# A change to a kernel

A Trainium2 kernel in raw Bass. Each change is traced through the code before it is run; then its result is given, and at the end why.

## The inputs

From the reference program:

~~~python
kernel_name = 'mk_macaron_d1_jaxref_r8_7b8864'
_drawn_inputs = setup_inputs
def setup_inputs(seed: int=0):
    np.random.seed(seed)
    _w = jnp.asarray
    def _L0_attn_setup():
        import jax, jax.numpy as jnp
        import numpy as np
        B, S, E, H, G = (2, 256, 256, 16, 4)
        D = E // H
        key = jax.random.key(seed)
        ks = jax.random.split(key, 7)
        scale = 1.0 / np.sqrt(E)
        x = jax.random.normal(ks[0], (B, S, E), dtype=jnp.float32)
        Wq = jax.random.normal(ks[1], (H, E, D), dtype=jnp.float32) * scale
        bq = jax.random.normal(ks[2], (H, D), dtype=jnp.float32) * 0.02
        Wk = jax.random.normal(ks[3], (G, E, D), dtype=jnp.float32) * scale
        bk = jax.random.normal(ks[4], (G, D), dtype=jnp.float32) * 0.02
        Wv = jax.random.normal(ks[5], (G, E, D), dtype=jnp.float32) * scale
        bv = jax.random.normal(ks[6], (G, D), dtype=jnp.float32) * 0.02
        return {'x': x, 'Wq': Wq, 'bq': bq, 'Wk': Wk, 'bk': bk, 'Wv': Wv, 'bv': bv}
    _L0_attn_in = _L0_attn_setup()
    def _L0_ffn_setup():
        import jax, jax.numpy as jnp
        import numpy as np
        H, I, E = (256, 512, 8)
        B, S = (2, 256)
        key = jax.random.key(seed)
        ks = jax.random.split(key, 5)
        scale = 0.02
        return {'hidden_states': jax.random.normal(ks[0], (B, S, H), dtype=jnp.float32), 'router_w': jax.random.normal(ks[1], (H, E), dtype=jnp.float32) * scale, 'gate_w': jax.random.normal(ks[2], (E, H, I), dtype=jnp.float32) * scale, 'up_w': jax.random.normal(ks[3], (E, H, I), dtype=jnp.float32) * scale, 'down_w': jax.random.normal(ks[4], (E, I, H), dtype=jnp.float32) * scale}
    _L0_ffn_in = _L0_ffn_setup()
    _d = {'L0_attn_x': _L0_attn_in['x'], 'L0_attn_Wq': _L0_attn_in['Wq'], 'L0_attn_bq': _L0_attn_in['bq'], 'L0_attn_Wk': _L0_attn_in['Wk'], 'L0_attn_bk': _L0_attn_in['bk'], 'L0_attn_Wv': _L0_attn_in['Wv'], 'L0_attn_bv': _L0_attn_in['bv'], 'L0_ffn_router_w': _L0_ffn_in['router_w'], 'L0_ffn_gate_w': _L0_ffn_in['gate_w'], 'L0_ffn_up_w': _L0_ffn_in['up_w'], 'L0_ffn_down_w': _L0_ffn_in['down_w']}
    _x0 = _d['L0_attn_x']
    _d['L0_attn_x'] = jax.random.normal(jax.random.fold_in(jax.random.key(seed), 1), (8, 256, 256), dtype=_x0.dtype)
    del _x0
    return _d
def setup_inputs(seed=0):
    import zlib
    import numpy as np
    out = dict(_drawn_inputs(seed))
    spreads = {}
    factors = {'L0_attn_bq': 8.0,
     'L0_attn_bk': 8.0,
     'L0_ffn_router_w': 4.376,
     'L0_ffn_gate_w': 4.08,
     'L0_ffn_up_w': 4.045,
     'L0_ffn_down_w': 4.043}
    for name, (base, spread) in spreads.items():
        noise = np.random.default_rng([zlib.crc32(name.encode()), seed]).standard_normal(out[name].shape)
        drawn = base * np.exp(spread * noise) if base else spread * noise
        out[name] = jnp.asarray(drawn.astype(out[name].dtype))
    for name, factor in factors.items():
        out[name] = (out[name] * factor).astype(out[name].dtype)
    return out
~~~

## The kernel

This version passes the check below. Parts that the changes do not touch are left out, as marked.

~~~python
from contextlib import ExitStack
import concourse.bass as bass
import numpy as np
from concourse import mybir
F32 = mybir.dt.float32
BF16 = mybir.dt.bfloat16
I32 = mybir.dt.int32
ALU = mybir.AluOpType
ACT = mybir.ActivationFunctionType
AX = mybir.AxisListType
P = 128
B, S, H = 8, 256, 256
T = B * S
NT = T // P
C = H // P
TB = S // P
NE, I = 8, 512
IC = I // P
BA = 5
TA = TB * BA
NO = 14
# ... lines 22 to 25 left out
NSB = NE + NO
NS = 2 * NE + NO
WE = 3 * C * I
NH, NG, D = 16, 4, 16
HG = NH // NG
PAD = 2 * T
EPS = 1e-5
RSQRT_MAGIC = float(0x5F3759DF)
NEG = -1e30
Q_PART = (0, 0, 0, 2, 1, 1)
K_PART = (2, 1, 0, 0, 0, 1)
KROWS = len(Q_PART) * D
# ... lines 38 to 48 stand in the diff
CONST_N = sum(CONST.values())
CONSTB = {"identb": P, "before": P, "ones": P, "iota": P, "toks": NT * 2, "mask": HG * P}
# ... lines 51 to 55 left out
def tile_of(p):
    return p if p < MIX or p >= NP else 2 * NE if p == MIX else p - 1
# ... lines 58 to 61 left out
def constants():
# ... lines 63 to 76 left out
    toks = np.zeros((P, NT, 2))
# ... lines 78 to 86 left out
def macaron(nc, x, wq, bq, wkv, bk, bv, router, wall, constf, constb, onerow,
            out):
    with ExitStack() as ctx:
        def sb(name, shape, dt=F32):
            return ctx.enter_context(nc.sbuf_tensor(name, shape, dt))
        def sem(name):
            return ctx.enter_context(nc.semaphore(name))
        def dram(name, shape, dt=F32):
# ... lines 95 to 100 stand in the diff
        wr = sb("wr", [P, C, NE])
        wrc = sb("wrc", [P, C, NE])
# ... lines 103 to 110 left out
        mv = sb("mv", [P, NT, 2])
        ve = sb("ve", [P, NT])
        hv = sb("hv", [P, NT], I32)
        rs = sb("rs", [P, NT], I32)
# ... lines 115 to 126 stand in the diff
        pos = sb("pos", [P, NT])
        gone = sb("gone", [P, TA])
# ... lines 129 to 142 left out
        rb = sb("rb", [P, NT], BF16)
        J = sb("J", [P, NT, NSB], BF16)
# ... lines 145 to 155 stand in the diff
                  ("xnT", (2, C, S)), ("PT", (2, 3 * 512)))
        area = sb("area", [P, full + sum(int(np.prod(d)) for _, d in shapes)])
# ... lines 158 to 179 left out
        xs, used = part(used, 2, H)
# ... lines 181 to 183 left out
        xg, used = part((QB - 1) * NH * S // 2, XG, H)
# ... lines 185 to 197 left out
        J1 = PTf[:, 0:NT * NV * NSB // 2].bitcast(BF16).rearrange("p (t k j) -> p t k j", t=NT, k=NV)
# ... lines 199 to 201 left out
        bank = [ctx.enter_context(nc.psum_tensor(f"bank{i}", [P, 512], F32)) for i in range(8)]
# ... lines 203 to 205 left out
        def cstb(name):
            return cb[:, CONSTB_AT[name]:CONSTB_AT[name] + CONSTB[name]]
        ident, identb = cst("ident"), cstb("identb")
        rsf = rs[:].bitcast(F32)
# ... lines 210 to 213 left out
        s_zero = sem("s_zero")
# ... lines 215 to 223 left out
        s_rs = [sem(f"s_rs{k}") for k in range(3)]
# ... lines 225 to 235 left out
        s_ex = [sem(f"s_ex{l}") for l in range(2)]
        s_oh = [sem(f"s_oh{l}") for l in range(2)]
        s_ra = [sem(f"s_ra{l}") for l in range(2)]
        s_ja = [sem(f"s_ja{l}") for l in range(2)]
# ... lines 240 to 243 left out
        s_jb = [sem(f"s_jb{l}") for l in range(2)]
# ... lines 245 to 247 left out
        f_g = [[sem(f"f_g{l}_{i}") for i in range(XG)] for l in range(2)]
# ... lines 249 to 281 left out
        a_o = sem("a_o")
        a_os = sem("a_os")
# ... lines 284 to 289 stand in the diff
        def tiles(k, i):
            b0, b1 = LN_GROUPS[k][i]
# ... lines 292 to 297 left out
        def ln_stats(k, i, seen):
            t0, t1 = tiles(k, i)
            nc.vector.wait_ge(dve, seen[0])
            for t in range(t0, t1):
                nc.vector.bn_aggr(mv[:, t, :], bn[:, t, :]).then_inc(dve, 1)
# ... lines 303 to 307 left out
            nc.vector.tensor_scalar(rs[:, t0:t1], hv[:, t0:t1], -1.0, RSQRT_MAGIC,
                                    ALU.mult, ALU.add).then_inc(s_st[k], 1)
        def link(ins, seen):
            seen[0] += 1
            ins.then_inc(dve, 1)
            nc.vector.wait_ge(dve, seen[0])
        def mark(ins, seen):
            seen[0] += 1
            ins.then_inc(dve, 1)
# ... lines 317 to 320 left out
        def newton(v, r, n, done, seen, steps=range(3)):
            for step in steps:
# ... lines 323 to 328 left out
                else:
                    last.then_inc(done, 1)
        def newton_dve(v, r, n, done, seen, beside=()):
# ... lines 332 to 348 left out
            last.then_inc(done, 1)
        def ln_newton(k, i, seen, eng=nc.gpsimd):
            t0, t1 = tiles(k, i)
            v, r, n = ve[:, t0:t1], rsf[:, t0:t1], nw[:, t0:t1]
            eng.wait_ge(s_st[k], i + 1)
            if eng is nc.gpsimd:
                newton(v, r, n, s_rs[k], seen)
                return
            beside = [lambda t=t: ln_sums(k, t, seen) for t in range(*tiles(k, i + 1))]
            newton_dve(v, r, n, s_rs[k], seen, beside)
# ... lines 359 to 368 stand in the diff
            nc.vector.wait_ge(s_x[b + 5], 32)
# ... lines 370 to 377 stand in the diff
            for t in round_tiles(b):
                mark(nc.vector.bn_aggr(mv[:, t, :], bn[:, t, :]), seen)
        def round_eps(b, seen):
            nc.vector.wait_ge(dve, seen[0])
            mark(nc.vector.tensor_scalar(of_round(ve[:], b), of_round(mv[:, :, 1], b), EPS, None, ALU.add), seen)
        def round_half(b, seen):
            nc.vector.wait_ge(dve, seen[0])
            mark(nc.vector.tensor_scalar(of_round(hv[:], b), of_round(ve[:].bitcast(I32), b), 1, None,
                                         ALU.arith_shift_right), seen)
        def round_guess(b, seen):
            nc.vector.wait_ge(dve, seen[0])
# ... lines 389 to 398 stand in the diff
            round_stats_done(b, seen)
            round_aggr(b, seen)
            round_eps(b, seen)
            round_half(b, seen)
            round_guess(b, seen)
        def ln_apply(b, eng=nc.vector, which=range(TB)):
            done, n = (s_rs[1], 1 + (b >= 1) + (b >= 4)) if b < 5 else (s_rs[2], b - 4)
            eng.wait_ge(done, n)
            if b >= 2:
                eng.wait_ge(s_xp[1], b - 1)
                eng.wait_ge(s_xn, TB * b)
            for i in which:
                t = TB * b + i
                eng.tensor_scalar(xn[:, b % 2, i, :], xt[:, t, :], mv[:, t, 0:1], rsf[:, t:t + 1],
                                  ALU.subtract, ALU.mult).then_inc(s_xn, 1)
        def ln_transpose(k, b, ps):
            if k == 0:
                nc.tensor.wait_ge(s_x[b], 16)
            elif k == 1:
                nc.tensor.wait_ge(s_xn, TB * (b + 1))
            else:
                nc.tensor.wait_ge(a_x3, NG * (b + 1))
            src = xn[:, b % 2] if k == 1 else xt[:, TB * b:TB * b + TB]
            o = ps[:].rearrange("p (c s) -> p c s", c=C)
            for i in range(TB):
                for c in range(C):
                    last = nc.tensor.transpose(o[:, c, i * P:(i + 1) * P],
                                               src[:, i, c * P:(c + 1) * P], ident)
            last.then_inc(s_xp[k], 1)
        def ln_evacuate(k, b, ps):
            nc.scalar.wait_ge(s_xp[k], b + 1)
            dst = xnT[:, b % 2] if k < 2 else xnrT[:]
            nc.scalar.copy(dst, ps[:].rearrange("p (c s) -> p c s", c=C)).then_inc(s_xs[k], 1)
# ... lines 432 to 438 left out
        def centre_dve():
            v = nc.vector
            v.wait_ge(s_wc, 1)
            v.tensor_tensor(wrc[:], wr[:], bank[5][:, 0:NE].unsqueeze(1).to_broadcast([P, C, NE]),
                            ALU.subtract).then_inc(s_wc, 1)
# ... lines 444 to 457 left out
        def logits_turn(phase):
            pe = nc.tensor
            t0, t1 = PHASE_TILES[phase]
            pe.wait_ge(s_lt, t1 // TB)
            for t in range(t0, t1):
                last = pe.transpose(bank[4][:, t * NE:(t + 1) * NE], lgT[:, t * P:(t + 1) * P], ident[0:NE, 0:NE])
            last.then_inc(s_lp[0], t1 // TB - t0 // TB)
# ... lines 465 to 472 left out
        def logits_copy(b, ps):
            a = nc.scalar
            a.wait_ge(s_lp[1], b + 1)
            a.copy(lg[:, TB * b:TB * b + TB], ps[:, 0:TB * NE].rearrange("p (t e) -> p t e", e=NE)).then_inc(s_ls, 1)
        def route_scale(l, phase):
            v = nc.vector
            t0, t1 = PHASE_TILES[phase]
            if l == 0:
                v.wait_ge(s_lp[0], t1 // TB)
                v.wait_ge(s_rs[0], phase + 1)
# ... lines 483 to 489 stand in the diff
        def route_exp(l, phase):
            a = nc.scalar
            t0, t1 = PHASE_TILES[phase]
            a.wait_ge(s_sg[l], phase + 1)
            a.activation(sg[:, t0:t1], sg[:, t0:t1], ACT.Exp, scale=-1.0).then_inc(s_ex[l], 1)
        def rows_written(eng, phase):
            if phase == 0:
                eng.wait_ge(s_rowa, 16 * BA)
            else:
                eng.wait_ge(s_rowb, 16 * (B - BA))
        def write_rows(eng, b):
# ... lines 501 to 538 stand in the diff
            link(v.tensor_tensor(rg[:, 0:TA], ranks[:, 0:TA * NE].rearrange("p (t e) -> p t e", e=NE),
                                 oh[:, 0:TA], ALU.mult), seen)
            link(v.tensor_reduce(pa[:], rg[:, 0:TA], AX.X, ALU.max), seen)
            mark(v.tensor_copy(rk[:, 0:TA], ranks[:, 0:TA * NE].rearrange("p (t e) -> p t e", e=NE)), seen)
            h = TA // 2
            for t in (0, h):
                v.tensor_tensor(R1[:, t:t + h, :], cstb("iota").unsqueeze(1).to_broadcast([P, h, P]),
                                pa[:, t:t + h].unsqueeze(2).to_broadcast([P, h, P]),
                                ALU.is_equal).then_inc(s_ja[l], 1)
        def slots(l, phase, seen, ps):
            v = nc.vector
# ... lines 550 to 567 stand in the diff
            v.wait_ge(dve, seen[0])
            mark(v.tensor_tensor(na[:, 1, :], ranks[:, P + NE:P + 2 * NE], na[:, 0, :], ALU.add), seen)
            mark(v.tensor_tensor(rk[:, TA:NT], ranks[:, TA * NE:P].rearrange("p (t e) -> p t e", e=NE),
                                 na[:, 0, :].unsqueeze(1).to_broadcast([P, NT - TA, NE]), ALU.add), seen)
            link(v.tensor_scalar(bt[:, 3, :], na[:, 0, :], float(P), None, ALU.min), seen)
            link(v.tensor_tensor(rem[:, 0, :], na[:, 1, :], bt[:, 3, :], ALU.subtract), seen)
            mark(v.tensor_tensor(bt[:, 2, :], cst("base"), bt[:, 3, :], ALU.subtract), seen)
            lower = cst("lower").rearrange("p (e f) -> p e f", e=NE)
            link(v.tensor_scalar(no[:], rem[:, 0, :], float(P), float(SUB - 1 - P), ALU.max, ALU.add), seen)
            link(v.tensor_scalar(no[:], no[:], SUB.bit_length() - 1, None, ALU.arith_shift_right), seen)
            link(v.tensor_tensor(lw[:], no[:].unsqueeze(1).to_broadcast([P, NE, NE]), lower, ALU.mult), seen)
            link(v.tensor_reduce(bt[:, 0, :], lw[:], AX.X, ALU.add), seen)
# ... lines 580 to 584 left out
            link(v.tensor_tensor(bt[:, 5, :], bt[:, 5, :], bt[:, 4, :], ALU.subtract), seen)
            link(v.scalar_tensor_tensor(out=rem[:, 1, :], in0=bt[:, 5, :], scalar=-float(SUB), in1=rem[:, 0, :],
                                        op0=ALU.mult, op1=ALU.add), seen)
            link(v.tensor_scalar(tl[:], rem[:, 1, :], float(P), -1.0, ALU.max, ALU.add), seen)
            link(v.tensor_scalar(tl[:], tl[:], P.bit_length() - 1, None, ALU.arith_shift_right), seen)
            mark(v.scalar_tensor_tensor(out=bt[:, 6, :], in0=bt[:, 5, :], scalar=float(SUB), in1=cst("end"),
                                        op0=ALU.mult, op1=ALU.add), seen)
            mark(v.tensor_tensor(bt[:, 7, :], bt[:, 5, :], bt[:, 0, :], ALU.add), seen)
            link(v.tensor_tensor(lw[:], tl[:].unsqueeze(1).to_broadcast([P, NE, NE]), lower, ALU.mult), seen)
            mark(v.tensor_scalar(bt[:, 7, :], bt[:, 7, :], -float(SUB), float(P), ALU.mult, ALU.add), seen)
            link(v.tensor_reduce(bt[:, 8, :], lw[:], AX.X, ALU.add), seen)
# ... lines 596 to 601 stand in the diff
            link(v.tensor_tensor(rg[:], rk[:], by_expert(cst("end")), ALU.is_ge), seen)
            mark(v.tensor_tensor(sg[:], rk[:], by_expert(bt[:, 6, :]), ALU.is_ge), seen)
            link(v.tensor_tensor(rg[:], rg[:], by_expert(bt[:, 3, :]), ALU.mult), seen)
            link(v.tensor_tensor(rg[:], rg[:], rk[:], ALU.add), seen)
            link(v.tensor_tensor(sg[:], sg[:], by_expert(bt[:, 7, :]), ALU.mult), seen)
            link(v.tensor_tensor(rg[:], rg[:], sg[:], ALU.add), seen)
            link(v.tensor_tensor(rg[:], rg[:], oh[:], ALU.mult), seen)
            mark(v.tensor_scalar(gone[:], pa[:], float(P), -float(P * NS), ALU.is_lt, ALU.mult), seen)
            link(v.tensor_reduce(pos[:], rg[:], AX.X, ALU.add), seen)
            link(v.tensor_tensor(pos[:, 0:TA], pos[:, 0:TA], gone[:], ALU.add), seen)
# ... lines 612 to 616 left out
        def rest_onehots(l):
            v = nc.vector
            v.tensor_tensor(J[:], jt[:].unsqueeze(2).to_broadcast([P, NT, NSB]),
                            cst("srow")[:, 0:NSB].unsqueeze(1).to_broadcast([P, NT, NSB]),
                            ALU.is_equal).then_inc(s_jj[l], 1)
            h = NT // 2
            for t in (0, h):
                v.tensor_tensor(R1[:, t:t + h, :], cstb("iota").unsqueeze(1).to_broadcast([P, h, P]),
                                rb[:, t:t + h].unsqueeze(2).to_broadcast([P, h, P]),
                                ALU.is_equal).then_inc(s_jb[l], 1)
# ... lines 627 to 637 stand in the diff
                                 cst("srow")[:, 0:NQ].unsqueeze(2).to_broadcast([P, NQ, NE]), ALU.is_le), seen)
            link(v.tensor_reduce(ef4[:, 0, :], eq4[:], AX.X, ALU.add), seen)
            link(v.tensor_scalar(ef4[:, 1, :], ef4[:, 0, :], float(NE - 1), float(P), ALU.min, ALU.mult), seen)
            v.tensor_scalar(widx[:], ef4[:, 1, :], cst("prow"), None, ALU.add).then_inc(s_us[l], 1)
            n = NO - 1
            link(v.tensor_tensor(eg[:], bt[0:1, 4, :].unsqueeze(1).to_broadcast([1, n, NE]),
                                 cst("srow")[0:1, 0:n].unsqueeze(2).to_broadcast([1, n, NE]), ALU.is_le), seen)
            link(v.tensor_reduce(ef[:, 0, :], eg[:], AX.X, ALU.add), seen)
            link(v.tensor_scalar(ef[:, 1, :], ef[:, 0, :], float(NE - 1), float(WE), ALU.min, ALU.mult), seen)
            v.tensor_copy(eoff[:, 0:n], ef[:, 1, :]).then_inc(s_us[l], 1)
            v.tensor_copy(eoff[:, n:n + 1], bt[0:1, 4, NE - 1:NE]).then_inc(s_us[l], 1)
        def warm(n=WARM, ps=bank[3]):
            for i in range(n):
                nc.tensor.matmul(ps[:], identb, cstb("mask"), start=True, stop=True)
        def first_ranks_pe(l, ranks, counts):
            pe = nc.tensor
            pe.wait_ge(s_oh[l], 1)
# ... lines 655 to 658 left out
            for s in range(1, TA):
                last = pe.matmul(ranks[:, s * NE:n], cstb("ones"), o2[:, 0:n - s * NE],
                                 start=False, stop=(s == TA - 1))
            last.then_inc(s_ra[l], 1)
        def first_counts_pe(ps):
            for t in range(TA):
                nc.tensor.matmul(ps[:, NV * NE:NV * NE + NE], cstb("ones"), oh[:, t, :],
                                 start=(t == 0), stop=(t == TA - 1))
        def first_slots_pe(l, ps):
            pe = nc.tensor
            for t in range(TA):
                if t == 0:
# ... lines 671 to 678 stand in the diff
            pe.wait_ge(s_oh[l], 2)
            n = (NT - TA) * NE
            o2 = oh[:].rearrange("p t e -> p (t e)")[:, TA * NE:]
            pe.matmul(ranks[:, TA * NE:P], cstb("before"), o2, start=True, stop=False)
            for s in range(1, NT - TA):
                pe.matmul(ranks[:, TA * NE + s * NE:P], cstb("ones"), o2[:, 0:n - s * NE],
                          start=False, stop=(s == NT - TA - 1))
            for t in range(TA, NT):
                last = pe.matmul(ranks[:, P + NE:P + 2 * NE], cstb("ones"), oh[:, t, :],
                                 start=(t == TA), stop=(t == NT - 1))
# ... lines 689 to 699 stand in the diff
            return eng.value_load(eoff[0:1, NO - 1:NO], min_val=0, max_val=NO - 1)
        def gather_from(table, dst, j, done):
            nc.gpsimd.indirect_dma_start(
                dst, None, table, bass.IndirectOffsetOnAxis(ap=gidx[:, bass.ds(j, 1)], axis=0)).then_inc(done, 16)
        def gather(l, j):
# ... lines 705 to 711 stand in the diff
                ffn_out[l], bass.IndirectOffsetOnAxis(ap=sidx[:, bass.ds(t, 1)], axis=0),
                ob[:, j % OB, :], None, bounds_check=T - 1, oob_is_err=False).then_inc(f_s[l][j % OB], 16)
# ... lines 714 to 716 left out
        def scattered(l, n):
            p = nc.gpsimd
# ... lines 719 to 725 stand in the diff
            scatter(l, j - 1)
            if j == 2 * NE + NO:
# ... lines 728 to 735 left out
        def ffn_pool(l, seen):
            p = nc.gpsimd
# ... lines 738 to 748 stand in the diff
                if j == FIRST_B:
# ... lines 750 to 755 stand in the diff
                    gather(l, j + XG - 1)
                if STAGE <= j < STAGE + NQ:
# ... lines 758 to 783 left out
        def ffn_gate_up(l, j, off):
# ... lines 785 to 789 left out
            for m, done in ((0, f_gp), (1, f_up)):
                ps = bank[2 * m + j % 2]
# ... lines 792 to 807 left out
                last.then_inc(done[l], 1)
# ... lines 809 to 846 left out
        def ffn_pe(l):
            pe = nc.tensor
            offs = [(tile_of(j) % NE) * WE for j in range(NP)]
# ... lines 850 to 856 stand in the diff
                if j == MIX:
                    pe.wait_ge(s_sw, 16 * NQ * (l + 1))
                if j == MIX + 1:
                    ffn_transpose_hidden(l, MIX)
                ffn_gate_up(l, j, offs[j])
# ... lines 862 to 875 stand in the diff
            further_pe(l, NP, used, offs[NP - 1])
        def ffn_act(l):
# ... lines 878 to 903 left out
                    with a.Else():
                        copy_hidden(n - 1)
# ... lines 906 to 930 stand in the diff
                if n >= OB:
# ... lines 932 to 938 stand in the diff
                v.wait_ge(f_up[l], n + 1)
                if not mixed(n):
                    if n >= 2:
                        v.wait_ge(f_y[l], n - 1)
                    out = hT[:, n % 2].rearrange("p i s -> p (i s)")
                else:
                    if mixed_before(n) >= 2:
                        v.wait_ge(f_hp[l], mixed_before(n) - 1)
                    out = hh[:, n % 2, :]
                v.tensor_tensor(out, sil[:, n % 2, :], bank[2 + n % 2][:], ALU.mult).then_inc(f_h[l], 1)
            def further(n, used):
# ... lines 950 to 952 left out
                with v.If(used > n - NP):
                    normalise(n)
                    hidden(n)
# ... lines 956 to 959 left out
            for j in range(NP):
                if j == 0:
# ... lines 962 to 986 stand in the diff
            if 0 in halves:
                pe.wait_ge(s_xs[1], b + 1)
            for m in halves:
                for c in range(C):
                    last = pe.matmul(ps[:, m * S:(m + 1) * S], wq_s[:, c, m * P:(m + 1) * P],
# ... lines 992 to 994 left out
        def a_proj_kv(b, ps=bank[6]):
            for c in range(C):
                last = nc.tensor.matmul(ps[:, 0:S], wkv_s[:, c, :], xnT[:, b % 2, c, :],
                                        start=(c == 0), stop=(c == C - 1))
            last.then_inc(a_kv, 1)
        def a_vt_act(b, ps=bank[6]):
# ... lines 1001 to 1004 left out
            a.copy(vT[NG * D:P], ps[NG * D:P, 0:S]).then_inc(a_vt, 1)
        def a_vt_pe(b, ps=bank[6]):
# ... lines 1007 to 1012 left out
        def a_split_act(b, ps=bank[7]):
# ... lines 1014 to 1035 left out
        def a_split_dve(b, ps=bank[6]):
            a_split_k(b, ps)
            a_split_v(b, ps)
        def a_split_k(b, ps=bank[6]):
# ... lines 1040 to 1043 left out
            v.tensor_scalar(k32[:], ps[0:NG * D, 0:S], bk_s[:], None, ALU.add).then_inc(a_k32, 1)
        def a_split_v(b, ps=bank[6]):
            v = nc.vector
            v.wait_ge(a_vp, b + 1)
            v.tensor_tensor(V[:, b % VB, :, :, 0:D],
                            ps[:, S:S + TB * NG * D].rearrange("p (t g d) -> p t g d", t=TB, g=NG),
                            bv_s[:].rearrange("p (g d) -> p g d", g=NG).unsqueeze(1).to_broadcast([P, TB, NG, D]),
                            ALU.add).then_inc(a_v, 1)
        def a_split_dve2(b, v=nc.vector):
# ... lines 1053 to 1055 left out
            v.tensor_tensor(qr[:], q32[:], qp[:, b % 2, 0], ALU.subtract).then_inc(a_qr, 1)
            v.wait_ge(a_qh, 2 * b + 2)
            v.tensor_tensor(kr[:], k32[:], kp[:, b % 2, 0], ALU.subtract).then_inc(a_qr, 1)
        def a_split_dve3(b, v=nc.vector):
            v.wait_ge(a_qm, 2 * b + 1)
            v.tensor_tensor(qp[:, b % 2, 2], qr[:], qp[:, b % 2, 1], ALU.subtract).then_inc(a_ql, 1)
            v.wait_ge(a_qm, 2 * b + 2)
            v.tensor_tensor(kp[:, b % 2, 2], kr[:], kp[:, b % 2, 1], ALU.subtract).then_inc(a_ql, 1)
        def a_stack(sp, b, parts=range(3)):
            r = b % QB
            if b >= QB and 0 in parts:
                sp.wait_ge(a_st, 3 * NG * (b - QB + 1))
            for part in parts:
                ready = (a_qh, a_qm, a_ql)[part]
                sp.wait_ge(ready, 2 * b + 1)
# ... lines 1071 to 1074 left out
                sp.wait_ge(ready, 2 * b + 2)
                third = kp[:, b % 2, part]
                for k in [k for k, q in enumerate(K_PART) if q == part]:
                    sp.dma_start(Ks[k * D:k * D + D, r].rearrange("d g s -> d (g s)"), third).then_inc(a_qs[r], 16)
        def stacks_written(b):
            return 16 * (len(Q_PART) + len(K_PART)) * (b // QB + 1)
        def a_max_row(sp, b):
            r = b % QB
            sp.wait_ge(a_ms, b + 1)
            sp.dma_start(Qs[KROWS:KROWS + 1, r].rearrange("o h s -> o (h s)"), mT[:]).then_inc(a_mq[r], 16)
# ... lines 1085 to 1107 left out
        def a_max_dve(m, u):
# ... lines 1109 to 1113 left out
            if u == 0:
                v.tensor_reduce(mxa[:, b % 2, 0, HG * g:HG * g + HG],
                                o[:].rearrange("p (h k) -> p h k", h=HG), AX.X, ALU.max).then_inc(a_am, 1)
            else:
                h0 = HG * g + 2 * (u - 1)
                v.tensor_reduce(mxa[:, b % 2, 1, h0:h0 + 2],
                                o[:].rearrange("p (h k) -> p h k", h=2), AX.X, ALU.max).then_inc(a_am, 1)
        def a_neg_dve(b):
# ... lines 1122 to 1125 left out
            v.tensor_scalar(nmx[:], mxa[:, b % 2], -1.0, None, ALU.mult).then_inc(a_nm, 1)
# ... lines 1127 to 1193 left out
        def a_heads_pe(n):
            pe = nc.tensor
            pe.wait_ge(a_os, n + 1)
            if n > LATE:
                pe.wait_ge(a_x3, n - 1)
            elif n == LATE:
                pe.wait_ge(a_am, 3 * NG * B)
            elif n >= 1:
                pe.wait_ge(a_x3, n)
# ... lines 1203 to 1214 left out
        def a_heads_add(n, seen):
            b, g = divmod(n, NG)
            nc.vector.wait_ge(dve, seen[0])
            xs = xt[:, TB * b:TB * b + TB, HG * D * g:HG * D * (g + 1)]
            nc.vector.tensor_tensor(xs, xs, at[:], ALU.add).then_inc(a_x3, 1)
# ... lines 1220 to 1223 left out
        def _(sp):
            for b in range(B):
                sp.dma_start(xt[:, TB * b:TB * b + TB, :],
                             x[S * b:S * b + S, :].rearrange("(t p) f -> p t f", p=P)).then_inc(s_x[b], 16)
            def load_expert(e):
                n = WE // 3
                for m in range(3):
                    sp.dma_start(W[:, e * WE + m * n:e * WE + (m + 1) * n],
# ... lines 1232 to 1237 stand in the diff
            for dst, src in ((wq_s[:], wq.rearrange("(c p) e -> p c e", p=P)),
                             (wkv_s[:], wkv.rearrange("(c p) e -> p c e", p=P)),
                             (bq_s[:], bq), (bk_s[:], bk), (bv_s[:], bv)):
                sp.dma_start(dst, src).then_inc(s_aw, 16)
            sp.wait_ge(s_fin[0], 1)
            for b in range(B):
                sp.dma_start(xt[:, TB * b:TB * b + TB, :],
                             x2d[S * b:S * b + S, :].rearrange("(t p) f -> p t f", p=P)).then_inc(s_x[b], 16)
            sp.dma_start(Ks[KROWS:KROWS + 1].rearrange("o r g s -> o (r g s)"), onerow).then_inc(s_one, 16)
            a_stack(sp, 0)
            a_stack(sp, 1)
            a_stack(sp, 2, (0, 1))
            a_max_row(sp, 0)
            a_stack(sp, 2, (2,))
            for b in range(B):
                if b + 1 < B:
# ... lines 1254 to 1259 stand in the diff
            nc.gpsimd.memset(V[:], 0.0).then_inc(s_const, 1)
            p.wait_ge(s_const, 1)
# ... lines 1262 to 1273 left out
            for n in range(NG * B):
# ... lines 1275 to 1281 left out
                if g == 3 and b < B - 3:
                    round_newton(b, seen)
                if n == LATE - 2:
# ... lines 1285 to 1290 stand in the diff
            a.dma_start(cf[:], constf).then_inc(s_cf, 16)
            a.dma_start(wr[:], router.rearrange("(c p) e -> p c e", p=P)).then_inc(s_wr, 16)
            a.dma_start(cb[:], constb).then_inc(s_cb, 16)
            for b in range(BA + 1):
                if b >= 2:
                    a.wait_ge(s_lr, b - 1)
                ln_evacuate(0, b, bank[6 + b % 2])
# ... lines 1298 to 1316 left out
            for n in range(NG * B):
# ... lines 1318 to 1336 left out
                if g == 3 and b >= 1:
                    logits_copy(b - 1, bank[6])
                if n == LATE:
                    route_exp(1, 0)
                if g == 3 and b + 4 < B:
                    ln_evacuate(1, b + 4, bank[6])
            write_rows(a, B - 1)
            ffn_act(1)
        @block.vector
# ... lines 1346 to 1351 stand in the diff
                if t == 1:
                    centre_dve()
# ... lines 1354 to 1358 left out
            route_choice(0, 0, seen)
# ... lines 1360 to 1391 left out
            for n in range(NG * B):
# ... lines 1393 to 1429 left out
                    round_guess(b, seen)
                if n == LATE:
# ... lines 1432 to 1447 stand in the diff
                a_heads_add(n, seen)
            ffn_dve(1, seen)
        @block.tensor
        def _(pe):
            pe.wait_ge(s_zero, 1)
            for i in range(WARM):
                pe.matmul(bank[3][:], R1[:, 0, :], R1[:, 0:4, :].rearrange("p t r -> p (t r)"), start=True, stop=True)
# ... lines 1455 to 1513 left out
            for n in range(NG * B):
# ... lines 1515 to 1544 left out
                if g == 0 and b + 3 < B:
                    if n >= 2:
                        pe.wait_ge(a_x3, n - 1)
# ... lines 1548 to 1596 left out
~~~

## The check

Each version is built for the chip and then run in the instruction-level simulator with its race detector on. The run must end, and the outputs must be finite and agree with the reference within bounds. A version can fail by a data race, a semaphore race, a deadlock, NaN or inf, wrong values, a read of memory that it has not written, or a refusal by the build. The simulator fills memory that was never written with NaN and refuses most reads of bytes that still belong to an earlier tile.

## Change 1, to the kernel above

~~~diff
--- before.py
+++ after.py
@@ -38,11 +38,12 @@
 EARLY = 3
 WARM = 10
 PHASE_TILES = ((0, TA), (TA, NT))
-NV = 11
+NV = 2
 XG, OB, QB, VB = NE, 4, 3, 4
 FIRST_B = 5
 STAGE = 8
-SIDE = (0, 3)
+SIDE = (0, 2)
+FINAL = B - 1
 LATE = NH // 4 * B - 7
 CONST = {"ident": P, "desc": NE, "lower": NE * NE, "srow": NSB, "base": NE, "end": NE, "over": NE, "prow": 1}
 CONST_AT = dict(zip(CONST, np.cumsum([0] + list(CONST.values())[:-1]).tolist()))
@@ -95,6 +96,7 @@
             return nc.dram_tensor(name, shape, dt).ap()
         rows = dram("rows", (T, H))
         x2d = dram("x2d", (T, H))
+        stats = [dram(f"stats{l}", (T, 4)) for l in range(2)]
         ffn_out = [x2d, out]
         W = sb("W", [P, NE * WE])
         xnrT = sb("xnrT", [P, C, S])
@@ -115,12 +117,11 @@
         nw = sb("nw", [P, NT])
         lg = sb("lg", [P, NT, NE])
         sg = sb("sg", [P, NT, NE])
-        pay = sb("pay", [P, NT, 3])
+        pay = sb("pay", [P, NT, 4])
+        mx = sb("mx", [P, NT])
         eq = sb("eq", [P, NT, NE])
         pm = sb("pm", [P, NT])
         oh = sb("oh", [P, NT, NE], BF16)
-        pr = sb("pr", [P, NT, 3])
-        vals = sb("vals", [P, NT, NV], BF16)
         rk = sb("rk", [P, NT, NE])
         rg = sb("rg", [P, NT, NE])
         pa = sb("pa", [P, TA], BF16)
@@ -145,11 +146,9 @@
         R1 = sb("R1", [P, NT, P], BF16)
         JV = sb("JV", [P, 2 * 3 * S], BF16)
         V1 = JV[:, 0:TA * NV * NE].rearrange("p (t k e) -> p t k e", t=TA, k=NV)
-        sl = sb("sl", [P, NV, NSB])
-        tf = sb("tf", [P, NSB])
         sidx = sb("sidx", [P, NS], I32)
         gidx = sb("gidx", [P, NS], I32)
-        ms = sb("ms", [P, 3, NS])
+        ms = sb("ms", [P, NS, 4])
         half = QB * NH * S // 2
         full = QB * (NH + NG) * S // 2
         shapes = (("xt", (NT, H)), ("q32", (2, S)), ("qr", (2, S)), ("qp", (2, 3, S)), ("xn", (2, TB, H)),
@@ -284,6 +283,8 @@
         a_ot = sem("a_ot")
         a_x3 = sem("a_x3")
         s_sw = sem("s_sw")
+        s_py = sem("s_py")
+        s_pt = sem("s_pt")
         s_fin = [sem(f"s_fin{l}") for l in range(2)]
         block = ctx.enter_context(nc.Block())
         LN_GROUPS = (((0, BA), (BA, B)), ((0, 1), (1, 4), (4, 5)))
@@ -359,10 +360,14 @@
         def of_round(a, b):
             a = a.rearrange("p (b t) -> p b t", t=TB)
             lo, hi = max(b - 1, 0), b + 5
+            if b == FINAL:
+                return a[:, B - 2:B]
             if b == 0:
                 return a[:, hi:hi + 1]
             return a[:, lo:hi + 1:hi - lo] if hi < B else a[:, lo:lo + 1]
         def round_tiles(b):
+            if b == FINAL:
+                return range(TB * (B - 2), NT)
             return ([TB * (b - 1) + i for i in range(TB)] if b >= 1 else []) + \
                    ([TB * (b + 5) + i for i in range(TB)] if b + 5 < B else [])
         def round_stats_next(b, seen):
@@ -370,8 +375,8 @@
             for t in range(TB * (b + 5), TB * (b + 6)):
                 mark(nc.vector.bn_stats(bn[:, t, :], xt[:, t, :]), seen)
         def round_stats_done(b, seen):
-            nc.vector.wait_ge(a_x3, NG * b)
-            for t in range(TB * (b - 1), TB * b):
+            nc.vector.wait_ge(a_x3, NG * B if b == FINAL else NG * b)
+            for t in range(TB * (b - 1), NT if b == FINAL else TB * b):
                 mark(nc.vector.bn_stats(bn[:, t, :], xt[:, t, :]), seen)
         def round_aggr(b, seen):
             nc.vector.wait_ge(dve, seen[0])
@@ -389,10 +394,10 @@
             nc.vector.tensor_scalar(of_round(rs[:], b), of_round(hv[:], b), -1.0, RSQRT_MAGIC,
                                     ALU.mult, ALU.add).then_inc(s_st[2], 1)
         def round_last(seen):
-            round_stats(B, seen)
-            round_newton(B, seen)
+            round_stats(FINAL, seen)
+            round_newton(FINAL, seen)
         def round_newton(b, seen, *part):
-            eng, steps = (nc.vector, newton_dve) if b == B else (nc.gpsimd, newton)
+            eng, steps = (nc.vector, newton_dve) if b == FINAL else (nc.gpsimd, newton)
             eng.wait_ge(s_st[2], b + 1)
             steps(of_round(ve[:], b), of_round(rsf, b), of_round(nw[:], b), s_rs[2], seen, *part)
         def round_stats(b, seen):
@@ -483,7 +488,7 @@
                 raw = bank[4][:, t0 * NE:t1 * NE].rearrange("p (t e) -> p t e", e=NE)
             else:
                 v.wait_ge(s_ls, t1 // TB)
-                v.wait_ge(s_rs[2], t1 // TB + 1)
+                v.wait_ge(s_rs[2], (t1 // TB + 1, FINAL + 1)[phase])
                 raw = lg[:, t0:t1]
             v.tensor_tensor(sg[:, t0:t1], raw, rsf[:, t0:t1].unsqueeze(2).to_broadcast([P, t1 - t0, NE]),
                             ALU.mult).then_inc(s_sg[l], 1)
@@ -501,38 +506,35 @@
             eng.wait_ge(a_x3, NG * (b + 1))
             eng.dma_start(rows[S * b:S * b + S, :].rearrange("(t p) f -> p t f", p=P),
                           xt[:, TB * b:TB * b + TB, :]).then_inc(s_rowa if b < BA else s_rowb, 16)
-        def route_choice(l, phase, seen, parts=(0, 1, 2)):
+        def route_choice(l, phase, seen):
             v = nc.vector
             t0, t1 = PHASE_TILES[phase]
             n = t1 - t0
-            sgt, eqt, pmt, payt, prt, valst = (a[:, t0:t1] for a in (sg, eq, pm, pay, pr, vals))
-            mxt = payt[:, :, 0]
+            sgt, eqt, pmt, payt, mxt = (a[:, t0:t1] for a in (sg, eq, pm, pay, mx))
             desc = cst("desc").unsqueeze(1).to_broadcast([P, n, NE])
-            if 0 in parts:
-                mark(v.tensor_copy(payt[:, :, 1], mv[:, t0:t1, 0]), seen)
-                mark(v.tensor_copy(payt[:, :, 2], rsf[:, t0:t1]), seen)
-                v.wait_ge(s_ex[l], phase + 1)
-                link(v.tensor_scalar(sgt, sgt, 1.0, None, ALU.add), seen)
-                link(v.reciprocal(sgt, sgt), seen)
-                link(v.tensor_reduce(mxt, sgt, AX.X, ALU.max), seen)
-            if 1 in parts:
-                link(v.tensor_tensor(eqt, sgt, mxt.unsqueeze(2).to_broadcast([P, n, NE]), ALU.is_equal), seen)
-                link(v.tensor_tensor(eqt, eqt, desc, ALU.mult), seen)
-                link(v.tensor_reduce(pmt, eqt, AX.X, ALU.max), seen)
-                v.tensor_tensor(oh[:, t0:t1], desc, pmt.unsqueeze(2).to_broadcast([P, n, NE]),
-                                ALU.is_equal).then_inc(s_oh[l], 1)
-            if 2 in parts:
-                mark(v.tensor_copy(valst[:, :, 0:2], cstb("toks").rearrange("p (t k) -> p t k", k=2)[:, t0:t1]), seen)
-                link(v.tensor_copy(valst[:, :, 2:5], payt), seen)
-                link(v.tensor_tensor(prt, payt, valst[:, :, 2:5], ALU.subtract), seen)
-                link(v.tensor_copy(valst[:, :, 5:8], prt), seen)
-                mark(v.tensor_tensor(valst[:, :, 8:11], prt, valst[:, :, 5:8], ALU.subtract), seen)
+            mark(v.tensor_copy(payt[:, :, 1], mv[:, t0:t1, 0]), seen)
+            mark(v.tensor_copy(payt[:, :, 2], rsf[:, t0:t1]), seen)
+            v.wait_ge(s_ex[l], phase + 1)
+            link(v.tensor_scalar(sgt, sgt, 1.0, None, ALU.add), seen)
+            link(v.reciprocal(sgt, sgt), seen)
+            link(v.tensor_reduce(mxt, sgt, AX.X, ALU.max), seen)
+            v.tensor_scalar(payt[:, :, 0], mxt, 0.5, None, ALU.mult).then_inc(s_py, 1)
+            link(v.tensor_tensor(eqt, sgt, mxt.unsqueeze(2).to_broadcast([P, n, NE]), ALU.is_equal), seen)
+            link(v.tensor_tensor(eqt, eqt, desc, ALU.mult), seen)
+            link(v.tensor_reduce(pmt, eqt, AX.X, ALU.max), seen)
+            v.tensor_tensor(oh[:, t0:t1], desc, pmt.unsqueeze(2).to_broadcast([P, n, NE]),
+                            ALU.is_equal).then_inc(s_oh[l], 1)
+        def write_stats(eng, l, phase):
+            t0, t1 = PHASE_TILES[phase]
+            eng.wait_ge(s_py, 2 * l + phase + 1)
+            eng.dma_start(stats[l][P * t0:P * t1, :].rearrange("(t p) k -> p t k", p=P),
+                          pay[:, t0:t1, :]).then_inc(s_pt, 16)
+        toks = cstb("toks").rearrange("p (t k) -> p t k", k=NV)
         def first_values(l, seen):
             v = nc.vector
-            v.wait_ge(dve, seen[0])
             v.wait_ge(s_oh[l], 1)
             v.tensor_tensor(V1, oh[:, 0:TA].unsqueeze(2).to_broadcast([P, TA, NV, NE]),
-                            vals[:, 0:TA].unsqueeze(3).to_broadcast([P, TA, NV, NE]), ALU.mult).then_inc(s_ja[l], 1)
+                            toks[:, 0:TA].unsqueeze(3).to_broadcast([P, TA, NV, NE]), ALU.mult).then_inc(s_ja[l], 1)
         def first_ranks(l, seen, ranks):
             v = nc.vector
             v.wait_ge(s_ra[l], 1)
@@ -550,18 +552,11 @@
             j0, n = ((0, NE), (NE, NSB))[phase]
             done = (s_ia, s_ib)[phase][l]
             v.wait_ge((s_sa, s_sb)[phase][l], 1)
-            link(v.tensor_copy(sl[:, :, 0:n], ps[:, 0:NV * n].rearrange("p (k j) -> p k j", k=NV)), seen)
-            link(v.scalar_tensor_tensor(out=tf[:, 0:n], in0=sl[:, 0, 0:n], scalar=float(PAD), in1=sl[:, 1, 0:n],
-                                        op0=ALU.add, op1=ALU.add), seen)
-            v.tensor_scalar(gidx[:, j0:j0 + n], tf[:, 0:n], float((TA * P, T)[phase] - 1), None,
-                            ALU.min).then_inc(done, 1)
-            v.tensor_copy(sidx[:, j0:j0 + n], tf[:, 0:n]).then_inc(done, 1)
-            msj = ms[:, :, j0:j0 + n]
-            link(v.tensor_tensor(msj, sl[:, 2:5, 0:n], sl[:, 5:8, 0:n], ALU.add), seen)
-            link(v.tensor_tensor(msj, msj, sl[:, 8:11, 0:n], ALU.add), seen)
+            v.tensor_scalar(gidx[:, j0:j0 + n], ps[:, 0:n], float(PAD), float((TA * P, T)[phase] - 1),
+                            ALU.add, ALU.min).then_inc(done, 1)
+            v.tensor_scalar(sidx[:, j0:j0 + n], ps[:, 0:n], float(PAD), None, ALU.add).then_inc(done, 1)
             if phase == 0:
                 mark(v.tensor_copy(na[:, 0, :], ps[:, NV * NE:NV * NE + NE]), seen)
-            link(v.tensor_scalar(msj[:, 0], msj[:, 0], 0.5, None, ALU.mult), seen)
         def rest_places(l, seen, ranks):
             v = nc.vector
             v.wait_ge(s_nb[l], 1)
@@ -596,6 +591,8 @@
             mark(v.tensor_tensor(bt[:, 4, :], bt[:, 8, :], tl[:], ALU.add), seen)
             link(v.scalar_tensor_tensor(out=bt[:, 7, :], in0=bt[:, 8, :], scalar=float(P), in1=bt[:, 7, :],
                                         op0=ALU.mult, op1=ALU.add), seen)
+        def rest_positions(l, seen):
+            v = nc.vector
             def by_expert(a):
                 return a.unsqueeze(1).to_broadcast([P, NT, NE])
             link(v.tensor_tensor(rk[:], rk[:], by_expert(bt[:, 2, :]), ALU.add), seen)
@@ -627,11 +624,8 @@
         def rest_values(l):
             v = nc.vector
             v.wait_ge(s_jj[l], 1)
-            h = NT // 2
-            for t in (0, h):
-                v.tensor_tensor(J1[:, t:t + h], J[:, t:t + h].unsqueeze(2).to_broadcast([P, h, NV, NSB]),
-                                vals[:, t:t + h].unsqueeze(3).to_broadcast([P, h, NV, NSB]),
-                                ALU.mult).then_inc(s_jb[l], 1)
+            v.tensor_tensor(J1, J[:].unsqueeze(2).to_broadcast([P, NT, NV, NSB]),
+                            toks.unsqueeze(3).to_broadcast([P, NT, NV, NSB]), ALU.mult).then_inc(s_jb[l], 1)
         def rest_experts(l, seen):
             v = nc.vector
             link(v.tensor_tensor(eq4[:], bt[:, 1, :].unsqueeze(1).to_broadcast([P, NQ, NE]),
@@ -671,8 +665,9 @@
                     pe.wait_ge(s_ja[l], 2)
                 if t == TA // 2:
                     pe.wait_ge(s_ja[l], 3)
-                last = pe.matmul(ps[:, 0:NV * NE], R1[:, t, :], V1[:, t].rearrange("p k e -> p (k e)"),
-                                 start=(t == 0), stop=(t == TA - 1))
+                for k in range(NV):
+                    last = pe.matmul(ps[:, 0:NE], R1[:, t, :], V1[:, t, k],
+                                     start=(t == 0 and k == 0), stop=(t == TA - 1 and k == NV - 1))
             last.then_inc(s_sa[l], 1)
         def rest_ranks_pe(l, ranks):
             pe = nc.tensor
@@ -689,11 +684,11 @@
             last.then_inc(s_nb[l], 1)
         def rest_slots_pe(l, ps):
             pe = nc.tensor
+            pe.wait_ge(s_jb[l], 3)
             for t in range(NT):
-                if t % (NT // 2) == 0:
-                    pe.wait_ge(s_jb[l], 3 + t // (NT // 2))
-                last = pe.matmul(ps[:, 0:NV * NSB], R1[:, t, :], J1[:, t].rearrange("p k j -> p (k j)"),
-                                 start=(t == 0), stop=(t == NT - 1))
+                for k in range(NV):
+                    last = pe.matmul(ps[:, 0:NSB], R1[:, t, :], J1[:, t, k],
+                                     start=(t == 0 and k == 0), stop=(t == NT - 1 and k == NV - 1))
             last.then_inc(s_sb[l], 1)
         def tiles_over(eng, l):
             eng.wait_ge(s_us[l], 3)
@@ -705,7 +700,9 @@
             table = (x, rows)[l]
             if l == 1 and j < NE:
                 table = rows[0:TA * P]
-            gather_from(table, xg[:, j % XG, :], tile_of(j), f_g[l][j % XG])
+            t = tile_of(j)
+            gather_from(table, xg[:, j % XG, :], t, f_g[l][j % XG])
+            gather_from(stats[l][0:TA * P] if j < NE else stats[l], ms[:, t, :], t, f_g[l][j % XG])
         def scatter(l, j):
             t = tile_of(j)
             nc.gpsimd.indirect_dma_start(
@@ -719,7 +716,7 @@
             for j in range(n - OB, n):
                 p.wait_ge(f_s[l][j % OB], 16 * (j // OB + 1))
             if n < 2 * NE + NO:
-                p.wait_ge(f_g[l][n % XG], 16 * (n // XG + 1))
+                p.wait_ge(f_g[l][n % XG], 32 * (n // XG + 1))
         def further_pool(l, j, used):
             p = nc.gpsimd
             p.wait_ge(f_o[l], j)
@@ -738,11 +735,9 @@
             p.wait_ge(s_ia[l], 2)
             if l == 1:
                 rows_written(p, 0)
+            p.wait_ge(s_pt, 32 * l + 16)
             for j in range(XG):
                 gather(l, j)
-            if l == 1:
-                round_newton(B - 2, seen)
-                round_newton(B - 1, seen)
             for j in range(1, NP):
                 p.wait_ge(f_o[l], j)
                 scatter(l, j - 1)
@@ -750,6 +745,7 @@
                     p.wait_ge(s_ib[l], 2)
                     if l == 1:
                         rows_written(p, 1)
+                    p.wait_ge(s_pt, 32 * l + 32)
                     for n in range(NE, FIRST_B + XG - 1):
                         gather(l, n)
                 if FIRST_B <= j and j + XG - 1 <= NP:
@@ -850,7 +846,10 @@
             for j in range(NP):
                 if j == 0:
                     ffn_transpose(l, 0)
-                    warm(3)
+                    if l == 0:
+                        warm(3)
+                    else:
+                        ln_transpose(2, B - 1, bank[4])
                 if l == 0 and j < NE:
                     pe.wait_ge(s_w[j], 48)
                     pe.nop().then_inc(s_pace, 1)
@@ -862,14 +861,12 @@
                 if j + 1 < NP:
                     ffn_transpose(l, j + 1)
                 if l == 1 and j == 0:
-                    ln_transpose(2, B - 1, bank[4])
-                if l == 1 and j == 1:
                     logits(B - 1, bank[7])
                 if j == SIDE[l]:
                     rest_ranks_pe(l, bank[7])
                 if j >= 1:
                     ffn_down(l, j - 1, offs[j - 1])
-                if j == SIDE[l] + 2:
+                if j == SIDE[l] + 3:
                     rest_slots_pe(l, bank[4])
                 if j == MIX - 2:
                     used = tiles_over(pe, l)
@@ -906,25 +903,26 @@
             for j in range(NP):
                 if j == 0:
                     copy_tile(0)
+                    if l == 1:
+                        ln_evacuate(2, B - 1, bank[4])
                 if j == MIX + 1:
                     copy_hidden(MIX)
                 gate(j)
                 if j + 1 < NP:
                     copy_tile(j + 1)
                 if l == 1 and j == 0:
-                    ln_evacuate(2, B - 1, bank[4])
+                    logits_copy(B - 1, bank[7])
                 if l == 1 and j == 1:
-                    logits_copy(B - 1, bank[7])
                     route_exp(1, 1)
             further(NP, tiles_over(a, l))
         def ffn_dve(l, seen):
             v = nc.vector
             def normalise(n):
-                v.wait_ge(f_g[l][n % XG], 16 * (n // XG + 1))
+                v.wait_ge(f_g[l][n % XG], 32 * (n // XG + 1))
                 if n >= 2:
                     v.wait_ge(f_xp[l], n - 1)
                 t = tile_of(n)
-                v.tensor_scalar(xs[:, n % 2, :], xg[:, n % XG, :], ms[:, 1, t:t + 1], ms[:, 2, t:t + 1],
+                v.tensor_scalar(xs[:, n % 2, :], xg[:, n % XG, :], ms[:, t, 1:2], ms[:, t, 2:3],
                                 ALU.subtract, ALU.mult).then_inc(f_xl[l], 1)
             def finish(n):
                 v.wait_ge(f_y[l], n + 1)
@@ -932,7 +930,7 @@
                     v.wait_ge(f_s[l][n % OB], 16 * (n // OB))
                 t = tile_of(n)
                 v.scalar_tensor_tensor(out=ob[:, n % OB, :], in0=bank[6][:, 0:H],
-                                       scalar=ms[:, 0, t:t + 1], in1=xg[:, n % XG, :],
+                                       scalar=ms[:, t, 0:1], in1=xg[:, n % XG, :],
                                        op0=ALU.mult, op1=ALU.add).then_inc(f_o[l], 1)
             def hidden(n):
                 v.wait_ge(f_si[l], n + 1)
@@ -962,25 +960,26 @@
                     normalise(0)
                 if j + 1 < NP:
                     normalise(j + 1)
-                hidden(j)
                 if l == 1 and j == 0:
                     round_last(seen)
                 if l == 1 and j == 1:
                     route_scale(1, 1)
-                if l == 1 and j == 2:
+                hidden(j)
+                if l == 1 and j == 1:
                     route_choice(1, 1, seen)
                 if j == SIDE[l]:
                     rest_places(l, seen, bank[7])
                 if j == SIDE[l] + 1:
+                    rest_positions(l, seen)
+                if j == SIDE[l] + 2:
                     rest_onehots(l)
-                if j == SIDE[l] + 2:
                     rest_values(l)
-                if j == SIDE[l] + 3:
-                    rest_experts(l, seen)
                 if j >= 1:
                     finish(j - 1)
-                if j == SIDE[l] + 2:
+                if j == SIDE[l] + 3:
                     slots(l, 1, seen, bank[4])
+                if j == SIDE[l] + 4:
+                    rest_experts(l, seen)
             further(NP, tiles_over(v, l))
         def a_proj_q(b, ps=bank[7], halves=(0, 1)):
             pe = nc.tensor
@@ -1232,6 +1231,8 @@
                                  wall[e * P:(e + 1) * P, m * n:(m + 1) * n]).then_inc(s_w[e], 16)
             for e in range(EARLY):
                 load_expert(e)
+            write_stats(sp, 0, 0)
+            write_stats(sp, 0, 1)
             for e in range(EARLY, NE):
                 sp.wait_ge(s_pace, e - EARLY + 1)
                 load_expert(e)
@@ -1254,6 +1255,8 @@
                     a_max_row(sp, b + 1)
                 if b + 3 < B:
                     a_stack(sp, b + 3)
+            write_stats(sp, 1, 0)
+            write_stats(sp, 1, 1)
         @block.gpsimd
         def _(p):
             seen = [0]
@@ -1285,6 +1288,8 @@
                     round_newton(B - 3, seen, (0, 1))
                 if n == LATE - 1:
                     round_newton(B - 3, seen, (2,))
+                if LATE + 2 <= n < LATE + 5:
+                    round_newton(B - 2, seen, (n - LATE - 2,))
             ffn_pool(1, seen)
         @block.scalar
         def _(a):
@@ -1346,6 +1351,7 @@
         def _(v):
             seen = [0]
             v.memset(R1[:, 0:4, :], 0.0).then_inc(s_zero, 1)
+            v.memset(pay[:], 0.0).then_inc(s_zero, 1)
             v.memset(avg, 1.0 / H).then_inc(s_avg, 1)
             for t in range(*tiles(0, 0)):
                 ln_sums(0, t, seen)
@@ -1432,16 +1438,13 @@
                     route_scale(1, 0)
                     round_stats(B - 2, seen)
                 if n == LATE + 1:
-                    route_choice(1, 0, seen, (0, 1))
+                    route_choice(1, 0, seen)
                 if n == LATE + 2:
-                    route_choice(1, 0, seen, (2,))
                     first_values(1, seen)
                 if n == LATE + 3:
                     first_ranks(1, seen, bank[4])
                 if n == LATE + 5:
                     slots(1, 0, seen, bank[4][:, P:])
-                if n == LATE + 6:
-                    round_stats(B - 1, seen)
             for n in (NG * B - 2, NG * B - 1):
                 a_heads_sum(n, seen)
                 a_heads_div(n, seen)
~~~

### Trace

1. Hunks in order.
 - Constants: NV 11→2, SIDE (0,2), FINAL = B-1 = 7.
 - DRAM: `stats[l]` (T,4). SBUF: `pay` is 4 wide, `mx` is new, `pr`, `vals`, `sl` and `tf` go, `ms` becomes [P,NS,4].
 - Semaphores `s_py` and `s_pt` are new.
 - Round helpers: the last round becomes 7 and covers batches 6 and 7; `route_scale` phase 1 waits for 8.
 - `route_choice` loses its parts and increments `s_py`; `write_stats` is new; `first_values` reads `toks`.
 - `slots` computes gidx and sidx from PSUM; `rest_places` is split; `rest_values` is one instruction.
 - `first_slots_pe` and `rest_slots_pe` accumulate NV products; the jb wait is 3.
 - `gather` issues two DMAs on `f_g`, with waits of 32; `ffn_pool` waits on `s_pt`.
 - PE, ACT and DVE side work moves among j = 0..6.
 - SP issues four `write_stats`; Pool runs round B-2 in the loop; DVE clears `pay`.

2. Rounds. Round 7 gives `a[:, 6:8]` and tiles 12..15, and `round_stats_done` takes `range(12, 16)` after a_x3 ≥ 32. Round 6 covers batch 5. The `s_st[2]` increments number 8 (rounds 0..7), so round 7 waits for 8. `route_scale(1, 0)` waits for 10//2+1 = 6, rounds 0..5, whose tiles are batches 0..4. `(t1 // TB + 1, FINAL + 1)[1]` = 8 newtons. LATE = 25, so Pool runs round 6 steps 0, 1, 2 at n = 27, 28, 29. The body of `newton` is partly left out, but `else: last.then_inc(done, 1)` closes the last step. Counts agree.

3. `pay`. `memset(pay)` is followed on the same engine by the column copies. `link` waits on later DVE instructions, and the Trainium skill's TensorE page describes DVE as strict FIFO, so columns 1, 2 and 3 are in place when column 0 increments `s_py`. The added `s_zero` increment comes second; PE's `wait_ge(s_zero, 1)` is met by the R1 memset. No unwritten byte reaches the DMA.

4. Slot sums. V1 is [P,10,2,8]; PE adds `V1[:, t, k]` for k = 0, 1 into `ps[:, 0:8]`, start only at (0,0), stop only at (9,1). Counts sit at columns 16..23. `start` clears bits and not data, so finished counts survive. Empty slots sum to 0, so `sidx` = PAD = 4096, beyond T-1 and dropped by `bounds_check`; gidx is clipped to 1279 or 2047. `tensor_scalar` with a PSUM input, immediates and an SBUF int32 output is legal. `s_ja` order: values 1, R1 halves 2 and 3, matching the PE waits.

5. rest_slots: `pe.wait_ge(s_jb[l], 3)`: `rest_onehots` gives 2 and `rest_values` the third. J1 takes 16·2·22/2 = 352 floats of PTf, smaller than before.

6. Does the moved side work deadlock in layer 1? PE j=0: transpose(0), `ln_transpose(2, 7, bank[4])`, gate_up(0), transpose(1), `logits(7)`. ACT: copy_tile(0), evacuate, gate(0), copy_tile(1), logits_copy. DVE: normalise(0), normalise(1), round_last, hidden(0). Then DVE j=1: normalise(2), route_scale, hidden(1), route_choice; ACT reaches route_exp after copy_tile(2), which needs normalise(2), already issued. PE's rest_ranks at j=2 waits for s_oh 2, given at DVE j=1. One-hots and values run at DVE j=4, rest_slots at PE j=5, slots at DVE j=5. Pool at j=5 waits f_o 5, finish(4), which precedes `slots`; normalise(8) comes only at j=7. No cycle appears. Bank 4: `a_x3` = 32 comes from DVE after its slots(1,0) read.

7. `f_g`: each tile adds 2·16; waits are 32·(n//8+1), one slot per semaphore, both DMAs inside the total. `ms[:, t, :]` has all 128 rows written because gidx is clipped into the table, and `stats[l][0:TA*P]` holds phase 0 only.

8. `s_pt`. One semaphore takes four DMAs of 16. Which increments can meet each wait? Pool, layer 0: `p.wait_ge(s_pt, 32 * l + 16)` = 16, then 32; layer 1: 48, then 64. On SP, `write_stats(sp, 0, 0)` is followed directly by `write_stats(sp, 0, 1)`. Between them stands only `eng.wait_ge(s_py, 2)`; SP never waits on `s_pt`.

9. Is the second DMA of layer 0 held until Pool has passed 16? It needs `s_py` = 2, given by `route_choice(0, 1)`. In `ffn_dve` the only choice is under `if l == 1 and j == 1`. The layer 0 call lies in the left-out stretch after `route_choice(0, 0, seen)`, before `ffn_dve(0)`. DVE's first wait on a gather is `normalise(0)` in `ffn_dve`. So nothing printed makes phase 1 wait for Pool or for the first DMA.

10. Consequence: both stats DMAs may be in flight at once. The Trainium skill's DMA page says that a DMA runs on up to 16 engines that each add 1, that completion is not FIFO per issuing engine, and that with two DMAs in flight on one semaphore a wait for the first can pass on the other's early increments. So 16 can be reached by, say, 10 from phase 0 and 6 from phase 1, and `gather` would read stats rows not yet landed. The same issuing queue does not repair that.

11. Layer 1: is 48 exposed too? `s_py` = 4 comes in `ffn_dve` j=1, after `normalise(0)` waited on `f_g`, which follows Pool's 48. That pair is ordered. The 32 and 64 waits are totals. Only the layer 0 wait for 16 is open. Neighbouring streams differ: rows use `s_rowa` and `s_rowb` with totals, x has one semaphore per batch, gathers one per slot.

12. DRAM side: phase 1 writes rows 1280..2047, the first gathers read rows 0..1279, disjoint, so no direct overlap there. Reuse of `pay` in layer 1 follows DVE's `f_g` waits on later gathers, issued after s_pt 32. `rest_experts` at j=6 in layer 1 precedes the STAGE = 8 use of widx.

13. Weighing. Shapes, counts, banks and the moved steps close. The remaining fault is Pool's wait for `s_pt` ≥ 16 with two unordered DMAs incrementing it. It is structural, not a matter of timing, and a race detector working on ordering should report it before any value is compared. The doubt is whether the detector takes two DMAs of one queue as ordered. The forecast is a semaphore race.

Verdict before the run: it fails with a semaphore race (chance of passing: 22 in 100).

### Result

The version failed with a semaphore race.

~~~text
SemaphoreRace: SP (I-72) increments semaphore 251:s_pt from 16 to 32 and is not ordered after Pool (I-310)'s wait for it >= 16, which can be met by SP (I-70) (incremented it to 16) and also by this update: on hardware the wait may pass after either.
~~~

## Trying a fix

Step 10 found it: SP's I-70 and I-72 are the two layer 0 `write_stats` DMAs, and Pool's I-310 is its wait for `s_pt` at 16. The second DMA must follow the first's completion; waiting on SP inside `write_stats` orders all four without another semaphore.

~~~diff
--- before.py
+++ after.py
@@ -528,4 +528,6 @@
             t0, t1 = PHASE_TILES[phase]
             eng.wait_ge(s_py, 2 * l + phase + 1)
+            if 2 * l + phase:
+                eng.wait_ge(s_pt, 16 * (2 * l + phase))
             eng.dma_start(stats[l][P * t0:P * t1, :].rearrange("(t p) k -> p t k", p=P),
                           pay[:, t0:t1, :]).then_inc(s_pt, 16)
~~~

SP now waits for 16, 32 and 48 before the second, third and fourth stats DMA, so every increment follows those an earlier wait counted. Each wait needs only DMAs that SP has already issued, so it adds no cycle, and the totals 16 to 64 stay. What remains is a hidden fault in the moved side work, the bank sharing or the doubled gathers, which the trace found closed. Chance of passing: 77 in 100.

The patched version passed the check.

The pass confirms that SP's wait for 16 between the layer 0 stats DMAs removes the race. It does not test the added waits for 32 and 48 alone, and the patched version was not run on a chip. The patch cures the fault. By step 11 layer 1 needed no further order, so the last two waits exceed the need. In layer 0 it gives up the overlap of the phase 0 and phase 1 stats writes. The try's "must follow the first's completion" is too strong: an order after Pool's wait for 16 would also have done.

## Why change 1 failed

For a wait for at least a count, an increment that the wait did not count is safe when it is ordered after the wait, or after the increments that the wait counted. Here it was neither. The first half stands in the message; the second is what the patched version supplies.

The ground on hardware is the one of step 10, so a chip could gather stale `stats` rows; not run. The kernel before the change had no `s_pt`.

The trace in hindsight. The forecast was right. Steps 8 to 10 decided it, and they hold.

Step 2 is false in "rounds 0..5, whose tiles are batches 0..4": by `of_round`, rounds 0, 1 and 2 also take batches 5, 6 and 7, so rounds 0..5 touch batches 0..7. Batches 0..4 are the ones that `route_scale(1, 0)` needs, so nothing turns on it.

Step 9 rested on a left-out layer 0 call of `route_choice`; the message shows that no order was found. Step 2 also leaned on a partly printed `newton`.

The result settles step 13's doubt for this wait: the increments of these two DMAs from SP are not taken as ordered.

To carry over. When a change puts several DMAs on one semaphore and a consumer waits for less than their total, check that each later DMA is issued only after that wait has passed, or after the DMAs that it counts have completed; issue from one queue gives no such order.
